# A change to a kernel

A Trainium2 kernel in raw Bass. Each change is traced through the code before it is run; then its result is given, and at the end why.

## The inputs

From the reference program:

~~~python
kernel_name = 'mk_recurrent_d2_jaxref_r8_3ac51d'
~~~

The reference program's inputs, by name, type and shape:

~~~text
L0_attn_x: float32 [8, 512, 128]
L0_attn_W: float32 [128, 384]
L0_attn_b: float32 [384]
L0_ffn_ln_g: float32 [128]
L0_ffn_ln_b: float32 [128]
L0_ffn_aw1: float32 [128, 512]
L0_ffn_ab1: float32 [512]
L0_ffn_aw2: float32 [512, 128]
L0_ffn_ab2: float32 [128]
L0_ffn_gate_w: float32 [128, 6]
L0_ffn_gate_b: float32 [6]
L0_ffn_ew1: float32 [6, 128, 256]
L0_ffn_eb1: float32 [6, 256]
L0_ffn_ew2: float32 [6, 256, 128]
L0_ffn_eb2: float32 [6, 128]
L0_ffn_gens: float32 [4, 128, 128]
L0_ffn_gc_w: float32 [256, 1]
L0_ffn_gc_b: float32 [1]
L1_attn_Mq: float32 [128, 512]
L1_attn_Mk: float32 [128, 512]
L1_attn_Mv: float32 [128, 128]
L1_ffn_Wg: float32 [128, 8]
L1_ffn_bg: float32 [8]
L1_ffn_W1: float32 [8, 128, 512]
L1_ffn_b1: float32 [8, 512]
L1_ffn_W2: float32 [8, 512, 128]
L1_ffn_b2: float32 [8, 128]
~~~

## The kernel

This version passes the check below. Parts that the changes do not touch are left out, as marked.

~~~python
import itertools
from contextlib import ExitStack
import concourse.bass as bass
from concourse import mybir
F32 = mybir.dt.float32
F32R = mybir.dt.float32r
ALU = mybir.AluOpType
ACT = mybir.ActivationFunctionType
AX = mybir.AxisListType
P = 128
EPS = 1e-5
BIG = 3.0e38
TAYLOR = 12
SQUARE = 4
def recurrent_d2_kernel(nc, x, W, b, ln_g, ln_b, aw1, ab1, aw2, ab2, gate_w, gate_b, ew1, eb1, ew2, eb2,
                        gens, gc_w, gc_b, Mq, Mk, Mv, Wg, bg, W1, b1, W2, b2, out):
    B, T, D = x.shape
    TT = T // P
    NT = B * TT
    AC = aw1.shape[1] // P
    E0, H0 = ew1.shape[0], ew1.shape[2]
    EC = H0 // P
    E1, H1 = W1.shape[0], W1.shape[2]
    HC = H1 // P
# ... lines 25 to 27 left out
    HT = T // HEADS
# ... lines 29 to 32 left out
    NTH = NT // 2
    NBH = 2 * NTH + E0 - 1
    NB0 = 2 * NBH
    DX = D + 1
    ROW_B, ROW_G, ROW_LB, ROW_AB1 = 0, 3, 4, 5
    ROW_EB1 = ROW_AB1 + AC
    ROW_B1 = ROW_EB1 + E0 * EC
    ROWS = ROW_B1 + E1 * HC
    with ExitStack() as ctx:
        def sb(name, shape, dt=F32):
            return ctx.enter_context(nc.sbuf_tensor(name, shape, dt))
        early = ctx.enter_context(ExitStack())
        def sbe(name, shape, dt=F32):
            return early.enter_context(nc.sbuf_tensor(name, shape, dt))
        def sem(name):
            return ctx.enter_context(nc.semaphore(name))
        x_all = sb("x_all", [P, NT, D])
# ... lines 50 to 56 left out
        xn_all = sb("xn_all", [P, NT, D])
# ... lines 58 to 72 left out
        pool_xy = sbe("pool_xy", [P, 2 * NTH * DX])
# ... lines 74 to 80 left out
        w_a2 = sbe("w_a2", [P, AC, DX])
        ab2_bc = sbe("ab2_bc", [P, DX])
# ... lines 83 to 103 left out
        w_u1 = sbe("w_u1", [P, AC * P])
# ... lines 105 to 108 left out
        lg2, tie, mo = (sbe(n, [P, NTH, E0]) for n in ("lg2", "tie", "mo"))
        m1, m2, mt, sl_f = (sbe(n, [P, NTH]) for n in ("m1", "m2", "mt", "sl_f"))
        dm, th, w1t, w2t = (sbe(n, [P, NT]) for n in ("dm", "th", "w1t", "w2t"))
        run0, off0, offo, gtk0, reset0 = (sbe(n, [P, E0, NTH]) for n in ("run0", "off0", "offo", "gtk0", "reset0"))
# ... lines 113 to 124 left out
        ld_w = sem("ld_w")
# ... lines 126 to 134 left out
        N_LD, N_LATE = 16 * 9, 16 * 7
# ... lines 136 to 153 left out
        def _(sp):
            xv = x.rearrange("b (t p) d -> p b t d", p=P)
            for i in range(B):
                sp.dma_start(x_all[:, i * TT:(i + 1) * TT, :], xv[:, i]).then_inc(ld_x[i], 16)
            sp.dma_start(w_gate[:, :], gate_w).then_inc(ld_gt, 16)
            sp.dma_start(gate_row[:, :], gate_b.partition_broadcast(P)).then_inc(ld_gt, 16)
            sp.dma_start(w_u1[:, :], aw1).then_inc(ld_w, 16)
            sp.dma_start(w_a2[:, :, 0:D], aw2.rearrange("(c p) d -> p c d", p=P)).then_inc(ld_w, 16)
            sp.dma_start(ab2_bc[:, 0:D], ab2.partition_broadcast(P)).then_inc(ld_w, 16)
            sp.dma_start(w_e1[:, :, :], ew1.rearrange("e d h -> d e h")).then_inc(ld_w, 16)
            sp.dma_start(w_e2[:, :, 0:D], ew2.rearrange("e (c p) d -> p (e c) d", p=P)).then_inc(ld_w, 16)
            sp.dma_start(eb2_sb[:, :], eb2).then_inc(ld_w, 16)
            sp.dma_start(gc_bc[:, 0, :], gc_w[0:D, :].rearrange("d a -> (d a)").partition_broadcast(P)).then_inc(ld_w, 16)
            sp.dma_start(gc_bc[:, 1, :], gc_w[D:2 * D, :].rearrange("d a -> (d a)").partition_broadcast(P)).then_inc(ld_w, 16)
            sp.dma_start(gcb_bc[:, :], gc_b.partition_broadcast(P)).then_inc(ld_w, 16)
# ... lines 169 to 176 left out
            for dst, n in ((x_half[0], NBH), (x_half[1], NBH), (x_sorted, NB)):
                sp.dma_start(dst.rearrange("(k p) d -> p k d", p=P),
                             zero[:, :].unsqueeze(1).broadcast_to([P, n, D])).then_inc(t_zf, 16)
# ... lines 180 to 200 left out
        def _(act):
# ... lines 202 to 205 left out
            act.dma_start(rows[ROW_AB1:ROW_AB1 + AC, :], rw(ab1)).then_inc(ld_r, 16)
# ... lines 207 to 219 left out
                mm = dve.bn_aggr(mv_st[par][:, t, :], bn[par][:, t, :])
            mm.then_inc(bn_ok, 1)
        @blk.vector
        def _(dve):
            for i in range(2):
                dve.wait_ge(ld_x[i], 16)
                statistics(dve, i, i, lambda t: x_all[:, i * TT + t, :])
        first = early.enter_context(ExitStack())
        def sbf(name, shape, dt=F32):
            return first.enter_context(nc.sbuf_tensor(name, shape, dt))
        scr = sbf("scr", [P, AC, D])
        xT = [sbf(f"xT{i}", [P, T]) for i in range(2)]
        qT = [sbf(f"qT{i}", [P, T]) for i in range(2)]
        kT = [sbf(f"kT{i}", [P, T]) for i in range(2)]
        va = [sbf(f"va{i}", [P, TT, D]) for i in range(2)]
        pr = [sbf(f"pr{i}", [P, T]) for i in range(2)]
        prT = [sbf(f"prT{i}", [P, T]) for i in range(2)]
        VBANK = (7, 3)
        nm0 = sbf("nm0", [P, 2])
        z0 = sbf("z0", [P, 2])
# ... lines 240 to 245 stand in the diff
        a_rt = sem("a_rt")
        a_rt_free = sem("a_rt_free")
        a_c = sem("a_c")
        a_dmr = sem("a_dmr")
        a_sl = sem("a_sl")
        a_ex = sem("a_ex")
        t_sc0 = [sem(f"t_sc0{i}") for i in range(2)]
        a_T = sem("a_T")
        a_xT = sem("a_xT")
        a_x2T = sem("a_x2T")
        a_qkv = sem("a_qkv")
        a_q = sem("a_q")
        a_v = sem("a_v")
        a_s = sem("a_s")
        a_dm = sem("a_dm")
        a_mx = sem("a_mx")
        a_p = sem("a_p")
        a_rz = sem("a_rz")
        a_pT = sem("a_pT")
        a_pTs = sem("a_pTs")
        a_o = sem("a_o")
        a_os = sem("a_os")
        @blk.gpsimd
        def _(pool):
            n = [0]
            def step(ins):
                ins.then_inc(st_pool, 1)
                n[0] += 1
                pool.wait_ge(st_pool, n[0])
            def scales(bt):
                par = bt % 2
                var = mv_st[par][:, :, 1]
                pool.wait_ge(bn_ok, bt + 1)
                if bt:
                    pool.wait_ge(st_ok, bt)
                step(pool.tensor_scalar(ve[:, :], var, EPS, None, ALU.add))
                pool.wait_ge(st_pool, n[0])
                pool.tensor_tensor(rs1[par][:, :], ve[:, :], half_neg[:, 0:TT], ALU.pow).then_inc(r1_ok, 1)
                pool.wait_ge(r1_ok, bt + 1)
                step(pool.tensor_tensor(ve[:, :], rs1[par][:, :], rs1[par][:, :], ALU.mult))
                step(pool.tensor_tensor(ve[:, :], ve[:, :], var, ALU.mult))
                step(pool.tensor_scalar(ve[:, :], ve[:, :], EPS, None, ALU.add))
                pool.tensor_tensor(rs2[par][:, :], ve[:, :], half_neg[:, 0:TT], ALU.pow).then_inc(st_ok, 1)
            def scatter(g):
                for slot_w in (slot1, slot2):
                    pool.indirect_dma_start(
                        out=x_half[g // NTH], out_offset=bass.IndirectOffsetOnAxis(ap=slot_w[:, g:g + 1], axis=0),
                        in_=xh[:, g, :], in_offset=None).then_inc(t_sc0[g // NTH], 16)
            scales(0)
            for bt in range(B):
                par = bt % 2
                pool.wait_ge(st_ok, bt + 1)
                for t in range(TT):
                    pool.wait_ge(a_xs, bt * TT + t + 1)
                    pool.tensor_tensor(xh[:, bt * TT + t, :], xn_all[:, bt * TT + t, :],
# ... lines 301 to 306 stand in the diff
                if bt == 1:
                    pool.memset(ones[:, :], 1.0).then_inc(t_cst, 1)
                    pool.memset(reset0[:, :, :], 1.0).then_inc(t_cst, 1)
                    pool.iota(thr[:, :], pattern=[[P, NT]], base=0, channel_multiplier=0,
                              allow_small_or_imprecise_dtypes=True).then_inc(t_cst, 1)
                    pool.iota(blk_no[:, :], pattern=[[1, NB]], base=0, channel_multiplier=0,
                              allow_small_or_imprecise_dtypes=True).then_inc(t_cst, 1)
                    pool.wait_ge(t_cst, 4)
                    pool.memset(reset0[:, :, 0:1], 0.0).then_inc(t_cst, 1)
                    pool.affine_select(out=tri[:, :], in_=ones[:, :], compare_op=ALU.is_gt, fill=0.0, base=0,
                                       pattern=[[1, P]], channel_multiplier=-1).then_inc(t_cst, 1)
                if bt == 5:
                    pool.wait_ge(a_sl, 1)
                    pool.wait_ge(t_zf, 16 * 3)
                if bt >= 5:
                    for g in range((bt - 5) * TT, (bt - 4) * TT):
                        scatter(g)
            for g in range(3 * TT, NTH):
                scatter(g)
            pool.wait_ge(a_sl, 2)
            for g in range(NTH, NT):
                scatter(g)
        ROUNDS = 2
        assert ROUNDS * (B - 2) == TAYLOR
        TURNED, SQUARED = TAYLOR, TAYLOR + 1
        e_done = lambda r: r + 1 if r <= SQUARED else SQUARED + 1 + 2 * (r - SQUARED)
        LAST = SQUARED + SQUARE + G - 1
        def phase1(eng, batch):
            for bt in range(B - 2):
                batch(bt, bt % 2, True, {1: [bt * ROUNDS], 8: [bt * ROUNDS + 1]})
            last_two(batch)
        def last_two(batch):
            batch(B - 2, 0, True, {1: [TURNED], 8: [SQUARED]})
            batch(B - 1, 1, False, {1: [SQUARED + 1], 3: [SQUARED + 2], 5: [SQUARED + 3], 7: [SQUARED + 4],
                                    8: [SQUARED + 5], 9: [SQUARED + 6]})
        @blk.tensor
        def _(pe):
            def turn_xs(bt, par):
                pe.wait_ge(a_xs, (bt + 1) * TT)
                pe.wait_ge(a_xT, bt + 1)
                for t in range(TT):
                    mm = pe.transpose(psum[0][:, t * P:(t + 1) * P], xn_all[:, bt * TT + t, :], ident[:, :])
                mm.then_inc(a_T, 1)
            def turn_xh(bt, par):
                pe.wait_ge(a_xh, (bt + 1) * TT)
# ... lines 352 to 354 left out
                mm.then_inc(a_T, 1)
# ... lines 356 to 387 left out
            def turn_weights(q):
                pe.wait_ge(a_v, B + 1)
                pe.wait_ge(a_rt_free, 2)
                if q == 0:
                    pe.wait_ge(ld_w, N_LD)
# ... lines 393 to 407 left out
            def ranks(h):
                pe.wait_ge(a_mo, h + 1)
                pe.wait_ge(t_cst, 6)
                for i, w in enumerate((tri, ones)):
                    mm = pe.matmul(psum[2][:, i * E0 * NTH:(i + 1) * E0 * NTH], w[:, :],
# ... lines 413 to 509 left out
            for q in range(2):
                for i in range(3):
                    e = 3 * q + i
                    mm = pe.matmul(psum[2 - q][:, i * DX:(i + 1) * DX], eb2T[:, e:e + 1].broadcast_to([P, P]),
# ... lines 514 to 516 left out
        def _(act):
# ... lines 518 to 521 left out
            def store_xT(bt, par):
                act.wait_ge(a_T, bt * 2 + 1 + 4)
# ... lines 524 to 526 left out
            def store_x2T(bt):
                act.wait_ge(a_T, bt * 2 + 2 + 4)
                act.activation(xn2T[:, bass.ds(bt * T, T)], psum[1][:, :], ACT.Identity, bias=col(ROW_LB),
                               scale=col(ROW_G)).then_inc(a_x2T, 1)
            def store_values(bt, t):
                act.wait_ge(a_rz, bt * TT + t + 3)
                act.wait_ge(a_o, bt * TT + t + 3)
                act.activation(s_all[:, bass.ds(bt * TT + t, 1), :].rearrange("p a d -> p (a d)"),
                               psum[VBANK[t % 2]][:, 0:P], ACT.Copy, scale=rz0[:, t % 2:t % 2 + 1]).then_inc(a_os, 1)
            store_x2T(0)
            def batch(bt, par, more, rounds):
                act.wait_ge(a_qkv, bt * 3 + 1)
                act.activation(qT[par][:, :], psum[2][:, :], ACT.Identity, bias=bqs[:, 0:1], scale=SC0)\
                    .then_inc(a_q, 1)
                act.wait_ge(a_qkv, bt * 3 + 2)
                act.activation(kT[par][:, :], psum[3][:, :], ACT.Identity, bias=col(ROW_B + 1), scale=1.0)\
                    .then_inc(a_q, 1)
                for t in range(TT):
# ... lines 545 to 547 left out
                    act.activation(pr[t % 2][:, 0:(t + 1) * P], psum[4 + t % 2][:, 0:(t + 1) * P], ACT.Exp,
                                   bias=nm0[:, t % 2:t % 2 + 1], scale=1.0,
# ... lines 550 to 564 left out
        def _(dve):
            dve.sem_inc(a_T, 4)
# ... lines 567 to 573 left out
            def norm(bt, par):
                dve.wait_ge(r1_ok, bt + 1)
                for t in range(TT):
                    g = bt * TT + t
                    dve.tensor_scalar(xn_all[:, g, :], x_all[:, g, :],
                                      mv_st[par][:, t, 0:1], rs1[par][:, t:t + 1],
                                      ALU.subtract, ALU.mult).then_inc(a_xs, 1)
            def store_round(r, bank):
                dve.wait_ge(e_mm, r + 2)
                if not isinstance(r, int) or r < TURNED:
                    dve.scalar_tensor_tensor(gE[:, :, :], groups(psum[bank][:, :]), coef[:, bass.ds(r, 1)],
                                             ident[:, :].unsqueeze(1).broadcast_to([P, G, D]),
                                             ALU.mult, ALU.add).then_inc(e_ev, 1)
# ... lines 587 to 594 left out
            def step(ins):
                ins.then_inc(a_c, 1)
                n_c[0] += 1
                dve.wait_ge(a_c, n_c[0])
            def store_gate(bt, at):
                dve.wait_ge(a_lgm, max(bt + 1, 2))
                dve.wait_ge(ld_gt, 32)
                dve.tensor_tensor(lg_all[:, bt * TT:(bt + 1) * TT, :],
                                  psum[2][:, at:at + TT * E0].rearrange("p (t e) -> p t e", t=TT),
                                  gate_row[:, :].unsqueeze(1).broadcast_to([P, TT, E0]), ALU.add).then_inc(a_lg, 1)
            over_e = lambda a: a.unsqueeze(2).broadcast_to([P, NTH, E0])
            over_t = lambda a: a.unsqueeze(2).broadcast_to([P, E0, NTH])
            flat0 = lambda a: a[:, :, :].rearrange("p e t -> p (e t)")
            def best(scores, m, oh):
                step(dve.tensor_reduce(m[:, :], scores, AX.X, ALU.max))
                step(dve.tensor_tensor(tie[:, :, :], scores, over_e(m[:, :]), ALU.is_equal))
                step(dve.tensor_tensor(tie[:, :, :], tie[:, :, :], rev[:, 0:1, 0:E0].broadcast_to([P, NTH, E0]), ALU.mult))
                step(dve.tensor_reduce(mt[:, :], tie[:, :, :], AX.X, ALU.max))
                step(dve.tensor_tensor(oh, tie[:, :, :], over_e(mt[:, :]), ALU.is_equal))
            def picks(h):
                half = slice(h * NTH, (h + 1) * NTH)
                dve.wait_ge(a_lg, (h + 1) * B // 2)
                best(lg_all[:, half, :], m1, oh1[:, half, :])
                step(dve.scalar_tensor_tensor(lg2[:, :, :], oh1[:, half, :], -BIG, lg_all[:, half, :], ALU.mult, ALU.add))
                best(lg2[:, :, :], m2, oh2[:, half, :])
                dve.tensor_tensor(mo[:, :, :], oh1[:, half, :], oh2[:, half, :], ALU.add).then_inc(a_mo, 1)
                dve.tensor_tensor(dm[:, half], m2[:, :], m1[:, :], ALU.subtract).then_inc(a_dmr, 1)
            def offsets(h):
                pre = psum[2][:, 0:E0 * NTH]
                tot = psum[2][:, E0 * NTH:2 * E0 * NTH]
                dve.wait_ge(a_rt, h + 1)
                dve.wait_ge(t_cst, 6)
                step(dve.tensor_tensor_scan(flat0(run0), flat0(reset0), tot, 0.0, ALU.mult, ALU.add))
                step(dve.tensor_tensor(flat0(off0), flat0(run0), tot, ALU.subtract))
                step(dve.tensor_tensor(flat0(off0), flat0(off0), pre, ALU.add))
                dve.tensor_copy(cnt0[:, :], run0[:, :, NTH - 1]).then_inc(a_rt_free, 1)
                dve.wait_ge(a_rt_free, h + 1)
            def first_blocks(h):
                step(dve.tensor_tensor(gtk0[:, :, :], over_t(cnt0[:, :]),
                                       thr[:, 0:NTH].unsqueeze(1).broadcast_to([P, E0, NTH]), ALU.is_gt))
                step(dve.tensor_reduce(nblk0[:, :], gtk0[:, :, :], AX.X, ALU.add))
                step(dve.tensor_tensor_scan(end0[:, :], ones[:, 0:E0], nblk0[:, :], 0.0, ALU.mult, ALU.add))
                step(dve.tensor_tensor(beg0[:, :], end0[:, :], nblk0[:, :], ALU.subtract))
                step(dve.tensor_scalar(beg0[:, :], beg0[:, :], float(P), None, ALU.mult))
            def slots(h):
                half = slice(h * NTH, (h + 1) * NTH)
                step(dve.tensor_tensor(off0[:, :, :], off0[:, :, :], over_t(beg0[:, :]), ALU.add))
                for oh, slot_w in ((oh1, slot1), (oh2, slot2)):
                    step(dve.tensor_tensor(offo[:, :, :], off0[:, :, :], oh[:, half, :].rearrange("p t e -> p e t"),
                                           ALU.mult))
# ... lines 645 to 649 left out
                step(dve.tensor_tensor(leb0[:, :, :], end0[:, :].unsqueeze(1).broadcast_to([P, NBH, E0]),
                                       blk_no[:, 0:NBH].unsqueeze(2).broadcast_to([P, NBH, E0]), ALU.is_le))
# ... lines 652 to 654 left out
            def weight_sums():
                dve.wait_ge(ld_w, N_LD)
                dve.wait_ge(aux_ok, 1)
                step(dve.tensor_tensor(scr[:, :, :], w_a2[:, :, 0:D], gc_bc[:, 0:1, :].broadcast_to([P, AC, D]), ALU.mult))
                dve.tensor_reduce(w_a2[:, :, D], scr[:, :, :], AX.X, ALU.add).then_inc(aux_ok, 1)
                dve.wait_ge(aux_ok, 2)
                step(dve.tensor_tensor(scr[:, 0, :], ab2_bc[:, 0:D], gc_bc[:, 0, :], ALU.mult))
                step(dve.tensor_reduce(gcb_half[:, :], scr[:, 0, :], AX.X, ALU.add))
                dve.tensor_scalar(gcb_half[:, :], gcb_half[:, :], gcb_bc[:, 0:1], 0.5, ALU.add, ALU.mult).then_inc(aux_ok, 1)
# ... lines 664 to 667 left out
            dve.tensor_scalar(bqs[:, :], col(ROW_B), SC0, None, ALU.mult).then_inc(cols_ok, 1)
            dve.wait_ge(cst, N_CST)
            dve.tensor_copy(gE[:, :, :], ident[:, :].unsqueeze(1).broadcast_to([P, G, D])).then_inc(g_ok, 1)
            dve.reciprocal(coef[:, :], coef[:, :]).then_inc(g_ok, 1)
            dve.wait_ge(e_mm, 1)
            dve.tensor_scalar(gAT[:, :, :], psum[4][:, :].rearrange("p (g d) -> p g d", g=G),
                              2.0 ** -SQUARE, None, ALU.mult).then_inc(g_ok, 1)
# ... lines 675 to 684 left out
            def batch(bt, par, more, rounds):
# ... lines 686 to 690 left out
                if bt + 2 < B:
                    dve.wait_ge(ld_x[bt + 2], 16)
                    statistics(dve, bt + 2, par, lambda t: x_all[:, (bt + 2) * TT + t, :])
                after(1)
                dve.wait_ge(a_qkv, bt * 3 + 3)
                dve.tensor_tensor(va[par][:, :, :], psum[2][:, :].rearrange("p (t d) -> p t d", t=TT),
                                  bv_bc[:, :].unsqueeze(1).broadcast_to([P, TT, D]), ALU.add).then_inc(a_v, 1)
# ... lines 698 to 753 left out
            dve.tensor_tensor(scr[:, 0, :], rot, gc_bc[:, 1, :], ALU.mult).then_inc(r_ev, 1)
# ... lines 755 to 760 left out
            for q in range(2):
                dve.wait_ge(r_mm, 5 + q)
                dve.tensor_tensor(b2x[:, 3 * q:3 * q + 3, :],
                                  psum[2 - q][:, 0:3 * DX].rearrange("p (i d) -> p i d", i=3),
                                  ab2_bc[:, :].unsqueeze(1).broadcast_to([P, 3, DX]), ALU.subtract).then_inc(w_ok, 1)
        first.close()
        NY, NW, LEAD = 6, 3, 3
        NU = 3
        CT = B * AC
        MBANK = (5, 6)
        ABANKS = ((4, 7), (5, 6))
        turns = sbe("turns", [P, 2 * P + 2 * NW * H0])
        take = lambda at, n: turns[:, at:at + n]
        xgT0 = [take(i * P, P) for i in range(2)]
        wst0 = [take(2 * P + i * H0, H0) for i in range(NW)]
        hT0 = [take(2 * P + (NW + i) * H0, H0) for i in range(NW)]
        ys0 = [sbe(f"ys0{i}", [P, DX]) for i in range(NY)]
        yg_first = sbe("yg_first", [P, 2 * NTH * DX])
        yg_half = [a.rearrange("p (t w d) -> p t w d", t=NTH, w=2) for a in (yg_first[:, :], pool_xy[:, :])]
        hid = [sbe(f"hid{i}", [P, T]) for i in range(NU)]
        rr = [take(i * T, T).rearrange("p (t d) -> p t d", t=TT) for i in range(2)]
        tanh_r = take(2 * T, T).rearrange("p (t d) -> p t d", t=TT)
# ... lines 783 to 789 stand in the diff
        o_ld = [sem(f"o_ld{i}") for i in range(NXG)]
        o_T = sem("o_T")
        o_Ts = sem("o_Ts")
        o_w = sem("o_w")
        o_up = sem("o_up")
        o_h = sem("o_h")
        o_dn = sem("o_dn")
        o_y = sem("o_y")
# ... lines 798 to 804 stand in the diff
        f_dn = sem("f_dn")
        f_c = sem("f_c")
        f_gz = sem("f_gz")
# ... lines 808 to 813 stand in the diff
        f_tr = sem("f_tr")
        f_q = sem("f_q")
        f_x1 = sem("f_x1")
        f_v3 = sem("f_v3")
        f_r3 = sem("f_r3")
        f_xs3 = sem("f_xs3")
        f_T3 = sem("f_T3")
        f_Ts3 = sem("f_Ts3")
        f_lg3 = sem("f_lg3")
        f_s3 = sem("f_s3")
        f_oh3 = sem("f_oh3")
        in_half = lambda h, t: yg_half[h][:, t % NTH, :, :]
        def expert_reader(eng, which):
            known = {}
            def expert(k):
                if k < NB0 and k not in known:
                    if k % NBH == 0:
                        eng.wait_ge(a_ex, k // NBH + 1)
                    _, (known[k],) = nc.values_load_multi_w_load_instructions(
                        ex0[0:1, k:k + 1], engines=[which], min_val=0, max_val=E0 - 1,
                        skip_runtime_bounds_check_because="the table is clipped to the number of experts")
                return known.get(k)
            return expert
        @blk.gpsimd
# ... lines 838 to 848 stand in the diff
                    pool.indirect_dma_start(
                        out=yg_half[h][:, g % NTH, w, :], out_offset=None, in_=y_half[h],
                        in_offset=bass.IndirectOffsetOnAxis(ap=slot_w[:, g:g + 1], axis=0)).then_inc(f_yg[g // TT], 16)
            def stored(blocks):
                for j in range(NY):
                    pool.wait_ge(o_st[j], 16 * ((blocks - 1 - j) // NY + 1))
            stored(NBH)
            for g in range(NTH):
                gather(g)
            pool.wait_ge(t_sc0[1], 16 * 2 * NTH)
            stored(NB0)
            def residual(bt):
                pool.wait_ge(f_u, bt + 1)
# ... lines 862 to 884 stand in the diff
            expert = expert_reader(pe, mybir.EngineType.PE)
            def turn_rows(k):
                pe.wait_ge(o_ld[k % NXG], 16 * (k // NXG + 1))
                if k:
                    pe.wait_ge(o_Ts, k)
                pe.transpose(psum[3][:, 0:P], xg0[k % NXG][:, :], ident[:, :]).then_inc(o_T, 1)
            def expert_up(k):
                pe.wait_ge(o_Ts, k + 1)
                pe.wait_ge(o_w, k + 1)
                if k == 1:
                    pe.wait_ge(w_ok, 6)
                if k > 1:
                    pe.wait_ge(o_h, k - 1)
                for c in range(EC):
                    mm = pe.matmul(psum[k % 2][:, c * P:(c + 1) * P], wst0[k % NW][:, c * P:(c + 1) * P], xgT0[k % 2][:, :],
                                   start=True, stop=True)
                mm.then_inc(o_up, 1)
            def expert_down(k):
                e = expert(k)
                pe.wait_ge(o_h, k + 1)
# ... lines 905 to 920 left out
            def up(c):
                bt, n = c // AC, c % AC
# ... lines 923 to 928 left out
            def down(c):
                bt, n = c // AC, c % AC
# ... lines 931 to 937 left out
                for t in range(TT):
                    dst = a[:, t * DX:(t + 1) * DX] if t < 3 else b_[:, 0:DX]
                    mm = pe.matmul(dst, hid[c % NU][:, t * P:(t + 1) * P], w_a2[:, n, :],
                                   start=(n == 0 and t in (0, 3)), stop=(n == AC - 1), skip_group_check=True)
                mm.then_inc(f_dn, 1)
            def next_T(bt):
                pe.wait_ge(f_xs3, bt + 1)
                pe.wait_ge(f_s3, bt) if bt else pe.wait_ge(o_Ts, NB0)
                for t in range(TT):
                    mm = pe.transpose(psum[3][:, t * P:(t + 1) * P], xn_all[:, bt * TT + t, :], ident[:, :])
                mm.then_inc(f_T3, 1)
            def next_scores(bt):
                pe.wait_ge(f_Ts3, bt + 1)
                for t in range(TT):
                    mm = pe.matmul(psum[3][:, t * E1:(t + 1) * E1], xn2T[:, bt * T + t * P:bt * T + (t + 1) * P], wg[:, :],
                                   start=True, stop=True)
                mm.then_inc(f_lg3, 1)
            pe.wait_ge(aux_ok, 3)
            pe.wait_ge(ld_late, N_LATE)
            up(0)
            up(1)
            for c in range(CT):
# ... lines 960 to 969 stand in the diff
                next_scores(bt)
        @blk.scalar
        def _(act):
            act.wait_ge(a_dmr, 2)
            act.activation(th[:, :], dm[:, :], ACT.Tanh, scale=0.5).then_inc(f_th, 1)
            expert = expert_reader(act, mybir.EngineType.Activation)
            for k in range(NB0):
                e = expert(k)
                expert(k + 1)
                act.wait_ge(o_up, k + 1)
                if k >= NW:
                    act.wait_ge(o_dn, k - NW + 1)
                for c in range(EC):
                    ins = act.activation(hT0[k % NW][:, c * P:(c + 1) * P], psum[k % 2][:, c * P:(c + 1) * P], ACT.Gelu,
                                         bias=cols[:, bass.ds(e * EC + (ROW_EB1 + c), 1)], scale=1.0)
                ins.then_inc(o_h, 1)
            def gelu(c):
                act.wait_ge(f_up, c + 1)
                if c >= NU:
                    act.wait_ge(f_dn, c - NU + 1)
                act.activation(hid[c % NU][:, :], psum[c % NU][:, :], ACT.Gelu, bias=col(ROW_AB1 + c % AC), scale=1.0)\
                    .then_inc(f_h, 1)
            def gate_tanh(bt):
                act.wait_ge(f_gz, bt + 1)
                act.wait_ge(aux_ok, 3)
                act.activation(gt[:, :], gz[:, :], ACT.Tanh, bias=gcb_half[:, 0:1], scale=0.5).then_inc(f_gt, 1)
                act.wait_ge(f_gt, bt + 1)
                if bt:
                    act.wait_ge(f_u, bt)
                act.activation(og[:, :], gt[:, :], ACT.Copy, bias=0.5, scale=-0.5).then_inc(f_og, 1)
                act.activation(gg[:, :], gt[:, :], ACT.Copy, bias=0.5, scale=0.5).then_inc(f_gg, 1)
            def first_part(bt):
                act.wait_ge(f_og, bt + 1)
                if bt > 1:
                    act.wait_ge(f_x1, bt - 1)
                a, b_ = (psum[i] for i in ABANKS[bt % 2])
                for t in range(TT):
                    src = a[:, t * DX:t * DX + D] if t < 3 else b_[:, 0:D]
                    ins = act.activation(rr[bt % 2][:, t, :], src, ACT.Copy, scale=og[:, t:t + 1])
                ins.then_inc(f_u, 1)
            def silu_tanh(bt):
                act.wait_ge(f_r, bt + 1)
# ... lines 1012 to 1017 stand in the diff
            gelu(0)
            for bt in range(B):
                gelu(bt * AC + 1)
                if bt > 1:
# ... lines 1022 to 1041 stand in the diff
            n_c = [0]
            def step(ins):
                ins.then_inc(f_c, 1)
                n_c[0] += 1
                dve.wait_ge(f_c, n_c[0])
            dve.wait_ge(ld_w, N_LD)
            dve.wait_ge(w_ok, 6)
            expert = expert_reader(dve, mybir.EngineType.DVE)
            def copy_weight(k):
                e = expert(k)
                if NW <= k <= LEAD + 1:
                    dve.wait_ge(o_up, k - NW + 1)
                dve.tensor_copy(wst0[k % NW][:, :], w_e1[:, bass.ds(e, 1), :].rearrange("p a h -> p (a h)")).then_inc(o_w, 1)
            def store_turned(k):
                dve.wait_ge(o_T, k + 1)
                if 1 < k <= LEAD:
                    dve.wait_ge(o_up, k - 1)
                dve.tensor_scalar(xgT0[k % 2][:, :], psum[3][:, 0:P], col(ROW_G), col(ROW_LB), ALU.mult, ALU.add)\
                   .then_inc(o_Ts, 1)
            def finish_block(k):
# ... lines 1062 to 1077 left out
            dve.tensor_scalar(w2t[:, :], th[:, :], 0.5, 0.5, ALU.mult, ALU.add)
            step(dve.tensor_scalar(w1t[:, :], th[:, :], -0.5, 0.5, ALU.mult, ALU.add))
            def gate_sums(bt):
                tiles = slice(bt * TT, (bt + 1) * TT)
                half = yg_half[bt * TT // NTH][:, bt * TT % NTH:bt * TT % NTH + TT, :, D]
                a, b_ = (psum[i] for i in ABANKS[bt % 2])
                dve.wait_ge(f_yg[bt], 16 * 2 * TT)
                dve.tensor_tensor(gz[:, :], half[:, :, 0], w1t[:, tiles], ALU.mult)
                step(dve.tensor_tensor(gz2[:, :], half[:, :, 1], w2t[:, tiles], ALU.mult))
                step(dve.tensor_tensor(gz[:, :], gz[:, :], gz2[:, :], ALU.add))
                dve.wait_ge(f_dn, (bt + 1) * AC)
                dve.tensor_tensor(gz[:, 0:3], gz[:, 0:3], a[:, 0:3 * DX].rearrange("p (t d) -> p t d", t=3)[:, :, D], ALU.add)
                dve.tensor_tensor(gz[:, 3:4], gz[:, 3:4], b_[:, D:DX], ALU.add).then_inc(f_gz, 1)
            def gate_scales(bt):
                tiles = slice(bt * TT, (bt + 1) * TT)
                dve.wait_ge(f_gg, bt + 1)
                dve.tensor_tensor(gw1[:, :], gg[:, :], w1t[:, tiles], ALU.mult)
                step(dve.tensor_tensor(gw2[:, :], gg[:, :], w2t[:, tiles], ALU.mult))
            def mix(bt):
                r = rr[bt % 2]
                dve.wait_ge(f_r0, bt + 1)
                for t in range(TT):
                    y = in_half(bt * TT // NTH, bt * TT + t)
                    ins = dve.scalar_tensor_tensor(r[:, t, :], y[:, 0, 0:D], gw1[:, t:t + 1], r[:, t, :], ALU.mult, ALU.add)
                step(ins)
                for t in range(TT):
                    y = in_half(bt * TT // NTH, bt * TT + t)
                    ins = dve.scalar_tensor_tensor(r[:, t, :], y[:, 1, 0:D], gw2[:, t:t + 1], r[:, t, :], ALU.mult, ALU.add)
                ins.then_inc(f_r, 1)
            def finish(bt):
                r = rr[bt % 2]
                dve.wait_ge(f_tr, bt + 1)
# ... lines 1110 to 1115 stand in the diff
                    ins = dve.bn_stats(bn3[:, t, :], x_all[:, bt * TT + t, :])
                step(ins)
                for t in range(TT):
# ... lines 1119 to 1130 stand in the diff
                                  bg_row[:, :].unsqueeze(1).broadcast_to([P, TT, E1]), ALU.add).then_inc(f_s3, 1)
            def next_route(a, b_):
                n = (b_ - a) * TT
                part = slice(a * TT, b_ * TT)
                d3 = lambda m: m.unsqueeze(2).broadcast_to([P, n, E1])
                dve.wait_ge(f_s3, b_)
                step(dve.tensor_reduce(mm3[:, part], sc3[:, part, :], AX.X, ALU.max))
                step(dve.tensor_tensor(tie3[:, part, :], sc3[:, part, :], d3(mm3[:, part]), ALU.is_equal))
                step(dve.tensor_tensor(tie3[:, part, :], tie3[:, part, :], rev[:, 0:1, :].broadcast_to([P, n, E1]), ALU.mult))
                step(dve.tensor_reduce(mt3[:, part], tie3[:, part, :], AX.X, ALU.max))
                dve.tensor_tensor(oh_all[:, part, :], tie3[:, part, :], d3(mt3[:, part]), ALU.is_equal).then_inc(f_oh3, 1)
            dve.memset(eps3[:, :], EPS).then_inc(f_c, 1)
            n_c[0] += 1
            dve.wait_ge(f_c, n_c[0])
            for bt in range(1, B + 3):
                if bt <= B:
                    gate_sums(bt - 1)
                if 2 <= bt <= B + 1:
                    finish(bt - 2)
                if bt <= B:
# ... lines 1151 to 1162 stand in the diff
        @blk.sync
        def _(sp):
            def load(k):
                if k in (0, NBH):
                    sp.wait_ge(t_sc0[k // NBH], 16 * 2 * NTH)
                if k >= NXG:
                    sp.wait_ge(o_T, k - NXG + 1)
                if k >= NY + LEAD:
                    sp.wait_ge(o_st[(k - LEAD) % NY], 16 * ((k - LEAD) // NY))
                sp.dma_start(xg0[k % NXG][:, :], x_half[k // NBH][k % NBH * P:(k % NBH + 1) * P, :]).then_inc(o_ld[k % NXG], 16)
            def store(k):
                sp.wait_ge(o_y, k + 1)
                sp.dma_start(y_half[k // NBH][k % NBH * P:(k % NBH + 1) * P, :], ys0[k % NY][:, :]).then_inc(o_st[k % NY], 16)
            for k in range(NXG - 1):
                load(k)
            for i in range(NB0 + LEAD):
                if i + NXG - 1 < NB0:
                    load(i + NXG - 1)
                if i >= LEAD:
                    store(i - LEAD)
# ... lines 1183 to 1217 left out
        part = lambda a, n: xn_all[:, a:a + n, :]
        row = lambda a, n=1: part(a, n).rearrange("p a d -> p (a d)")
        xg, xgT, ys = ([row(a), row(a + 1)] for a in (0, 2, 4))
        wst, hT = ([row(a, HC), row(a + HC, HC)] for a in (6, 6 + 2 * HC))
        yg, th3, ob = (part(i * TT, TT) for i in range(3))
# ... lines 1223 to 1295 left out
        def _(pool):
# ... lines 1297 to 1300 left out
            def sum_up(k, part):
                rows = bass.ds(k * TT, TT)
                if part == 0:
                    pool.wait_ge(g_th, k * 2 + 2)
                    pool.wait_ge(g_st, k * 16 + 16)
                    pool.tensor_tensor(ob[:, :, :], th3[:, :, :], yg[:, :, :], ALU.mult).then_inc(g_c, 1)
                elif part == 1:
                    pool.wait_ge(mb_free, turn_use(k * 2 + 1) + 1)
                    pool.wait_ge(g_c, k * 2 + 1)
                    pool.tensor_tensor(ob[:, :, :], ob[:, :, :], s1[:, rows, :], ALU.mult).then_inc(g_c, 1)
                else:
                    pool.wait_ge(g_c, k * 2 + 2)
                    pool.tensor_tensor(ob[:, :, :], ob[:, :, :], x_all[:, rows, :], ALU.add).then_inc(g_o, 1)
            def body(bt, kind, last):
                for n in range(ST):
                    if isinstance(bt, int) and bt < BEFORE:
# ... lines 1317 to 1319 left out
                        for g in range(min(now * 3 // 8, NT), min((now + 1) * 3 // 8, NT)):
                            pool.indirect_dma_start(
                                out=x_sorted, out_offset=bass.IndirectOffsetOnAxis(ap=slot[:, g:g + 1], axis=0),
                                in_=xn_all[:, g, :], in_offset=None).then_inc(t_sc, 16)
                    if kind == SUMS and n in (2, ST // 2 + 2):
                        pool.wait_ge(g_sl, (bt - 4) * 2 + n // (ST // 2) + 1)
                    if n % 2 == 0:
# ... lines 1327 to 1332 left out
                        pool.tensor_tensor(vs[s][:, :, :],
                                           vt[bt % 2][:, n // 2 % TT, :, :].rearrange("p j d -> p (j d)")
                                           .unsqueeze(1).broadcast_to([P, 2, D]),
                                           rz[:, 2 * s:2 * s + 2].unsqueeze(2).broadcast_to([P, 2, D]),
                                           ALU.mult).then_inc(n_vs, 1)
# ... lines 1338 to 1360 left out
            for part in range(3):
                sum_up(B - 1, part)
# ... lines 1363 to 1477 left out
        def _(act):
# ... lines 1479 to 1494 left out
            def body(bt, kind, last):
                def tanh_y(k):
                    act.wait_ge(g_y, (k + 1) * 16 * TT)
                    act.wait_ge(g_o, k + 1)
                    act.activation(th3[:, :, :], yg[:, :, :], ACT.Tanh, scale=0.5).then_inc(g_th, 1)
                    act.wait_ge(g_th, k * 2 + 1)
                    act.activation(th3[:, :, :], th3[:, :, :], ACT.Copy, bias=0.5, scale=0.5).then_inc(g_th, 1)
                for i in range(IT):
# ... lines 1503 to 1510 left out
                    for ab in range(2):
                        if ab and i % 2 == 0 and (bt, i) in use_no:
                            store_pair(use_no[bt, i], MIXED[i][1], bt + 1)
                        act.activation(pb[s + ab][:, :], psum[score_banks(k) + ab], ACT.Exp,
                                       bias=nmx[:, s + ab:s + ab + 1], scale=1.0,
# ... lines 1516 to 1518 left out
            def make(stage, k, par):
# ... lines 1520 to 1523 left out
                elif stage == UP:
# ... lines 1525 to 1527 left out
                    for c in range(HC // 2):
                        ins = act.activation(hT[par][:, c * P:(c + 1) * P], up_part(par, c), ACT.Relu,
                                             bias=cols[:, bass.ds(e * HC + (ROW_B1 + c), 1)], scale=1.0)
                    ins.then_inc(m_h, 1)
# ... lines 1532 to 1534 left out
        def _(dve):
# ... lines 1536 to 1540 left out
            def then(ins):
                ins.then_inc(t_c, 1)
                made[0] += 1
                dve.wait_ge(t_c, made[0])
            per_e = lambda a: a.unsqueeze(2).broadcast_to([P, E1, NT])
# ... lines 1546 to 1549 left out
            def counts():
                then(dve.tensor_tensor_scan(et(run), et(reset), tot, 0.0, ALU.mult, ALU.add))
                then(dve.tensor_tensor(et(off), et(run), tot, ALU.subtract))
                then(dve.tensor_tensor(et(off), et(off), pre, ALU.add))
                then(dve.tensor_copy(cnt[:, :], run[:, :, NT - 1]))
                then(dve.tensor_tensor(gtk[:, :, :], per_e(cnt[:, :]),
                                       thr[:, :].unsqueeze(1).broadcast_to([P, E1, NT]), ALU.is_gt))
            def first_blocks():
                then(dve.tensor_reduce(nblk[:, :], gtk[:, :, :], AX.X, ALU.add))
                then(dve.tensor_tensor_scan(end[:, :], ones[:, 0:E1], nblk[:, :], 0.0, ALU.mult, ALU.add))
                then(dve.tensor_tensor(beg[:, :], end[:, :], nblk[:, :], ALU.subtract))
                then(dve.tensor_scalar(beg[:, :], beg[:, :], float(P), None, ALU.mult))
            def slots():
                then(dve.tensor_tensor(off[:, :, :], off[:, :, :], per_e(beg[:, :]), ALU.add))
                then(dve.tensor_tensor(off[:, :, :], off[:, :, :], oh_all[:, :, :].rearrange("p t e -> p e t"),
                                       ALU.mult))
                then(dve.tensor_reduce(slot_f[:, :], off[:, :, :].rearrange("p e t -> p t e"), AX.X, ALU.add))
                dve.tensor_copy(slot[:, :], slot_f[:, :]).then_inc(t_slot, 1)
            def block_experts():
                then(dve.tensor_tensor(leb[:, :, :], end[:, :].unsqueeze(1).broadcast_to([P, NB, E1]),
                                       blk_no[:, :].unsqueeze(2).broadcast_to([P, NB, E1]), ALU.is_le))
# ... lines 1571 to 1573 left out
            def store_v(u, bt):
# ... lines 1575 to 1578 left out
                for r in range(2):
                    for e in range(2):
                        ins = dve.tensor_copy(dst[r * HT:(r + 1) * HT, :, :, e, :],
                                              src[e * HT:(e + 1) * HT, :, :, r, :])
                ins.then_inc(mb_free, 1)
# ... lines 1584 to 1587 left out
            def take_heads(u, g):
# ... lines 1589 to 1591 left out
                for half in range(2):
                    for j in range(2):
                        ins = dve.tensor_copy(tiles[half * HT:(half + 1) * HT, g % 2, :, :, j, :],
                                              src[j * HT:(j + 1) * HT, half, :, :, j, :])
                ins.then_inc(mb_free, 1)
# ... lines 1597 to 1631 left out
            def make(stage, k, par):
                if stage == UP:
# ... lines 1634 to 1636 left out
                    for c in range(HC // 2, HC):
                        ins = dve.tensor_scalar(hT[par][:, c * P:(c + 1) * P], up_part(par, c),
                                                cols[:, bass.ds(e * HC + (ROW_B1 + c), 1)], 0.0, ALU.add, ALU.max)
                    ins.then_inc(m_h2, 1)
# ... lines 1641 to 1704 left out
~~~

## The check

Each version is built for the chip and then run in the instruction-level simulator with its race detector on. The run must end, and the outputs must be finite and agree with the reference within bounds. A version can fail by a data race, a semaphore race, a deadlock, NaN or inf, wrong values, a read of memory that it has not written, or a refusal by the build. The simulator fills memory that was never written with NaN and refuses most reads of bytes that still belong to an earlier tile. The race detector takes semaphore waits and drains, with what follows from them, as order. Queue order serves between TensorE's matmuls and transposes, except in the row-tile case below; on another engine it does not order a compute instruction's write after an earlier compute instruction's read, whatever the distance. It also counts as data races, when nothing orders them, two engines on one PSUM bank and 32-partition quadrant, reads included; two matmuls from different row tiles of one tiling mode into one bank and quadrant; and two Pool instructions in which different Q7 cores both read or both write the same 16 partitions, the cores being counted from each operand's start partition. A wait on an engine's compute instruction covers its earlier compute instructions. Most reads of SBUF or PSUM bytes last written under another tensor's name are refused, padding included.

## Change 1, to the kernel above

~~~diff
--- before.py
+++ after.py
@@ -240,6 +240,7 @@
         rz0 = sbf("rz0", [P, 2])
         a_xs = sem("a_xs")
         a_xh = sem("a_xh")
+        f_xa = sem("f_xa")
         a_lgm = sem("a_lgm")
         a_lg = sem("a_lg")
         a_mo = sem("a_mo")
@@ -301,6 +302,13 @@
                                        rs2[par][:, t:t + 1].broadcast_to([P, D]), ALU.mult).then_inc(a_xh, 1)
                 if bt + 1 < B:
                     scales(bt + 1)
+                if 2 <= bt <= 5:
+                    pool.wait_ge(ld_w, N_LD)
+                    for i in range(bt * 2 - 4, bt * 2 - 2):
+                        pool.wait_ge(a_T, i * 2 + 1 + 4)
+                        part = xn_all[:, i * TT:(i + 1) * TT, :]
+                        pool.tensor_tensor(part, part, ab2_bc[:, 0:D].unsqueeze(1).broadcast_to([P, TT, D]), ALU.add)\
+                            .then_inc(f_xa, 1)
                 if bt == 0:
                     pool.memset(zero[:, :], 0.0).then_inc(t_z, 1)
                     pool.memset(ab2_bc[:, D:DX], 0.0).then_inc(aux_ok, 1)
@@ -783,7 +791,7 @@
         gz, gz2, gt, gg, og, gw1, gw2 = (sbe(n, [P, TT]) for n in ("gz", "gz2", "gt", "gg", "og", "gw1", "gw2"))
         sc3, tie3 = (sbe(n, [P, NT, E1]) for n in ("sc3", "tie3"))
         mm3, mt3 = (sbe(n, [P, NT]) for n in ("mm3", "mt3"))
-        ve3, r3, eps3 = (sbe(n, [P, TT]) for n in ("ve3", "r3", "eps3"))
+        ve3, r3, nb3, eps3 = (sbe(n, [P, TT]) for n in ("ve3", "r3", "nb3", "eps3"))
         bn3 = sbe("bn3", [P, TT, 6])
         mv3 = sbe("mv3", [P, TT, 2])
         mq_ok = sem("mq_ok")
@@ -798,7 +806,6 @@
         o_st = [sem(f"o_st{i}") for i in range(NY)]
         f_th = sem("f_th")
         f_w = sem("f_w")
-        f_xa = sem("f_xa")
         f_yg = [sem(f"f_yg{i}") for i in range(B)]
         f_up = sem("f_up")
         f_h = sem("f_h")
@@ -808,6 +815,7 @@
         f_gt = sem("f_gt")
         f_og = sem("f_og")
         f_gg = sem("f_gg")
+        f_nb = sem("f_nb")
         f_u = sem("f_u")
         f_r0 = sem("f_r0")
         f_r = sem("f_r")
@@ -838,11 +846,6 @@
         def _(pool):
             pool.wait_ge(ld_late, N_LATE)
             pool.tensor_scalar(mq[:, :], mq[:, :], SC1, None, ALU.mult).then_inc(mq_ok, 1)
-            pool.wait_ge(ld_w, N_LD)
-            for bt in range(B):
-                part = xn_all[:, bt * TT:(bt + 1) * TT, :]
-                pool.tensor_tensor(part, part, ab2_bc[:, 0:D].unsqueeze(1).broadcast_to([P, TT, D]), ALU.add)\
-                    .then_inc(f_xa, 1)
             def gather(g):
                 h = g // NTH
                 for w, slot_w in enumerate((slot1, slot2)):
@@ -862,23 +865,23 @@
                 pool.wait_ge(f_xa, bt + 1)
                 pool.tensor_tensor(rr[bt % 2][:, :, :], rr[bt % 2][:, :, :], xn_all[:, bt * TT:(bt + 1) * TT, :], ALU.add)\
                     .then_inc(f_r0, 1)
-            def new_x(bt):
-                pool.wait_ge(f_q, bt + 1)
-                xb = x_all[:, bt * TT:(bt + 1) * TT, :]
-                pool.tensor_tensor(xb, xb, rr[bt % 2][:, :, :], ALU.add).then_inc(f_x1, 1)
             def power(bt):
                 pool.wait_ge(f_v3, bt + 1)
+                if bt:
+                    pool.wait_ge(f_xs3, bt)
                 pool.tensor_tensor(r3[:, :], ve3[:, :], half_neg[:, 0:TT], ALU.pow).then_inc(f_r3, 1)
-            for bt in range(B + 2):
-                if 2 <= bt:
-                    new_x(bt - 2)
-                if 1 <= bt <= B:
+            for g in range(4):
+                gather(NTH + g)
+            for bt in range(1, B + 2):
+                first = 4 + (0, 2, 4, 6, 8, 9, 11)[bt - 1] if bt < B else NTH
+                if bt <= B:
                     residual(bt - 1)
+                if first < NTH:
+                    gather(NTH + first)
                 if 2 <= bt:
                     power(bt - 2)
-                if bt < 6:
-                    for g in range(NTH + (0, 4, 7, 10, 12, 14)[bt], NTH + (4, 7, 10, 12, 14, 16)[bt]):
-                        gather(g)
+                if first + 1 < NTH and bt != 5:
+                    gather(NTH + first + 1)
         @blk.tensor
         def _(pe):
             pe.wait_ge(a_os, B * TT + 2)
@@ -960,10 +963,10 @@
                 bt, n = c // AC, c % AC
                 if c + 2 < CT:
                     up(c + 2)
-                if n == 0 and bt > 2:
+                if n == 2 and bt > 2:
                     next_T(bt - 3)
                 down(c)
-                if n == 1 and bt > 2:
+                if n == 3 and bt > 2:
                     next_scores(bt - 3)
             for bt in range(B - 3, B):
                 next_T(bt)
@@ -1012,6 +1015,13 @@
                 if bt:
                     act.wait_ge(f_q, bt)
                 act.activation(tanh_r[:, :, :], rr[bt % 2][:, :, :], ACT.Tanh, scale=0.5).then_inc(f_tr, 1)
+            def next_norm(bt):
+                act.wait_ge(f_nb, bt + 1)
+                act.wait_ge(f_r0, bt + 1)
+                for t in range(TT):
+                    ins = act.activation(xn_all[:, bt * TT + t, :], x_all[:, bt * TT + t, :], ACT.Identity,
+                                         bias=nb3[:, t:t + 1], scale=r3[:, t:t + 1])
+                ins.then_inc(f_xs3, 1)
             def next_store(bt):
                 act.wait_ge(f_T3, bt + 1)
                 act.activation(xn2T[:, bt * T:(bt + 1) * T], psum[3][:, :], ACT.Copy).then_inc(f_Ts3, 1)
@@ -1022,20 +1032,25 @@
                     silu_tanh(bt - 2)
                 if bt:
                     gate_tanh(bt - 1)
+                if bt:
+                    first_part(bt - 1)
+                if bt > 2:
+                    next_norm(bt - 3)
+                gelu(bt * AC + 2)
+                gelu(bt * AC + 3)
                 if bt > 2:
                     next_store(bt - 3)
-                if bt:
-                    first_part(bt - 1)
-                gelu(bt * AC + 2)
-                gelu(bt * AC + 3)
                 if bt + 1 < B:
                     gelu(bt * AC + 4)
             silu_tanh(B - 2)
             gate_tanh(B - 1)
+            first_part(B - 1)
+            next_norm(B - 3)
             next_store(B - 3)
-            first_part(B - 1)
+            next_norm(B - 2)
             silu_tanh(B - 1)
             next_store(B - 2)
+            next_norm(B - 1)
             next_store(B - 1)
         @blk.vector
         def _(dve):
@@ -1110,6 +1125,9 @@
                 step(dve.scalar_tensor_tensor(r[:, :, :], tanh_r[:, :, :], 1.0, r[:, :, :], ALU.add, ALU.mult))
                 dve.scalar_tensor_tensor(r[:, :, :], r[:, :, :], 0.5, s_all[:, bt * TT:(bt + 1) * TT, :],
                                          ALU.mult, ALU.mult).then_inc(f_q, 1)
+                dve.wait_ge(f_q, bt + 1)
+                xb = x_all[:, bt * TT:(bt + 1) * TT, :]
+                dve.tensor_tensor(xb, xb, r[:, :, :], ALU.add).then_inc(f_x1, 1)
             def next_stats(bt):
                 dve.wait_ge(f_x1, bt + 1)
                 for t in range(TT):
@@ -1119,12 +1137,11 @@
                     ins = dve.bn_aggr(mv3[:, t, :], bn3[:, t, :])
                 step(ins)
                 dve.tensor_tensor(ve3[:, :], mv3[:, :, 1], eps3[:, :], ALU.add).then_inc(f_v3, 1)
-            def next_norm(bt):
+            def next_shift(bt):
                 dve.wait_ge(f_r3, bt + 1)
-                for t in range(TT):
-                    ins = dve.tensor_scalar(xn_all[:, bt * TT + t, :], x_all[:, bt * TT + t, :], mv3[:, t, 0:1], r3[:, t:t + 1],
-                                            ALU.subtract, ALU.mult)
-                ins.then_inc(f_xs3, 1)
+                if bt:
+                    dve.wait_ge(f_xs3, bt)
+                dve.scalar_tensor_tensor(nb3[:, :], mv3[:, :, 0], -1.0, r3[:, :], ALU.mult, ALU.mult).then_inc(f_nb, 1)
             def next_scores(bt):
                 dve.wait_ge(f_lg3, bt + 1)
                 dve.tensor_tensor(sc3[:, bt * TT:(bt + 1) * TT, :], psum[3][:, 0:TT * E1].rearrange("p (t e) -> p t e", t=TT),
@@ -1151,12 +1168,12 @@
                     gate_scales(bt - 1)
                 if 2 <= bt <= B + 1:
                     next_stats(bt - 2)
+                if bt <= B:
+                    mix(bt - 1)
+                if 2 <= bt <= B + 1:
+                    next_shift(bt - 2)
                 if 3 <= bt:
                     next_scores(bt - 3)
-                if 2 <= bt <= B + 1:
-                    next_norm(bt - 2)
-                if bt <= B:
-                    mix(bt - 1)
                 if bt == B + 1:
                     next_route(0, B - 1)
             next_route(B - 1, B)
~~~

### Trace

1. Hunks, in order.
 - f_xa is declared in the early phase instead of the late one.
 - The Pool main loop gains, for 2 <= bt <= 5, a wait on ld_w, waits on a_T and in-place adds of ab2_bc to xn_all, each with f_xa += 1.
 - nb3 [P, TT] is added, and the late f_xa declaration goes.
 - Semaphore f_nb is added.
 - The late Pool block loses its ld_w wait and its B adds.
 - new_x leaves Pool. power gains a wait on f_xs3. The gathers and the loop are reordered.
 - PE moves next_T to n == 2 and next_scores to n == 3.
 - ACT gains next_norm (x_all, nb3, r3 to xn_all) and a new order.
 - DVE's finish gains the x_all add. next_norm becomes next_shift. mix moves ahead of next_shift and next_scores.

2. Sizes. "assert ROUNDS * (B - 2) == TAYLOR" with 2 and 12 gives B = 8. psum[0] takes TT slices of 128 columns and one bank holds 512 fp32, and the tail ABANKS uses t < 3 plus t = 3, so TT = 4. Then NT = 32 and NTH = 16.

3. The new adds. "for i in range(bt * 2 - 4, bt * 2 - 2)" gives i = 0, 1 at bt = 2; 2, 3 at bt = 3; 4, 5 at bt = 4; 6, 7 at bt = 5. In total f_xa reaches 8, as residual(7) needs. The question is whether each i is available when Pool asks for it.

4. The wait is "pool.wait_ge(a_T, i * 2 + 1 + 4)". DVE starts the count with "dve.sem_inc(a_T, 4)". turn_xs and turn_xh each add 1 per batch, and store_xT and store_x2T wait for bt*2+1+4 and bt*2+2+4. So the threshold for i means turn_xs(i) is done. The lines that order the turns are left out, but those two thresholds fix two increments a batch.

5. First trip, bt = 2. Pool has issued xh for batches 0 to 2 and scales(3). i = 0 needs 5 and i = 1 needs 7; both turns rest on r1_ok 1 and 2, long given. The write follows PE's read by a_T. It also follows Pool's own read of xn_all for xh, because scales(3) waits on st_pool for instructions later in the queue, and such a wait covers the earlier ones. ld_w >= N_LD brings in ab2_bc[:, 0:D]; its nine loads come from SP. This trip is sound.

6. Middle trip, bt = 3: i = 2, 3, needing 9 and 11. Batch 3 has been read for xh in this trip and scales(4) follows. turn_xs(3) rests on norm(3), which rests on r1_ok >= 4, given in trip 2. Sound as well.

7. bt = 4: i = 4 needs 13, which is available. i = 5 needs 15, so turn_xs(5), hence norm(5), hence r1_ok >= 6. scales(5) ran just before in this trip, so that wait can be met. But xh for batch 5 is read only in trip 5, through "pool.tensor_tensor(xh[:, bt * TT + t, :], xn_all[:, bt * TT + t, :],". That read would now see xn_all + ab2, a wrong value. Between the add on batch 5 and this read, the waits are st_ok >= 6 and a_xs, both given before the add; no wait covers the add. This is a read after write on Pool with no semaphore between, though the bytes are the same partitions and so the same Q7 cores.

8. bt = 5: i = 6 needs 17. turn_xs(6) needs a_xs >= 28, from norm(6), which needs r1_ok >= 7. scales(6) is called in this trip ahead of the add, so it can be met. It also needs turn_xh(5), whose a_xh >= 24 is issued in this trip.

9. i = 7 needs 19. turn_xs(7) runs "pe.wait_ge(a_xs, (bt + 1) * TT)", that is a_xs >= 32. The last four increments come from norm(7), which runs "dve.wait_ge(r1_ok, bt + 1)", that is r1_ok >= 8. r1_ok rises once per scales call. Calls made by Pool so far: scales(0) before the loop, then scales(1) to scales(6) in trips 0 to 5, seven in all. scales(7) is issued in trip 6, behind this wait on the same queue.

10. Can a_T reach 19 otherwise? turn_xh(6) needs a_xh >= 28, and Pool's xh for batch 6 also belongs to trip 6; a_xh stands at 24. Available increments: 4 at the start, turn_xs(0) to (6) = 7, turn_xh(0) to (5) = 6, total 17. The wait wants 19. The cycle is Pool waits on PE, PE on DVE, DVE on Pool's scales(7). No timing opens it.

11. The remaining places. ACT's next_norm waits f_nb (after f_x1, f_v3 and f_r3) and f_r0, so residual's read of xn_all precedes the overwrite. Its operands are SBUF with [P, 1] bias and scale, which the Trainium skill's ScalarE page allows; Identity computes x*r3 + nb3 with nb3 = -mean*r3.

12. power's overwrite of r3 waits f_xs3 >= bt, after ACT's read and, through f_nb, DVE's. nb3 is rewritten after the same f_xs3. next_stats overwrites mv3 after finish's steps, which cover the earlier next_shift. x_all's add in finish waits f_q; first_part's reuse of rr waits f_x1. No fault found there.

13. Late order: residual(bt-1) waits f_u, which ACT gives in first_part(bt-1) ahead of next_norm(bt-3); next_norm(bt-3) needs power(bt-3) and next_shift(bt-3), which Pool and DVE reach one trip earlier. PE's next_T at n == 2 has its f_xs3 before gelu(bt*AC+2). No cycle there.

14. Weighing. The stop at i = 7 follows from printed counts, 17 against 19, on every schedule. The unordered read of batch 5 in step 7 comes slightly earlier and may be reported as a data race; its values would also be wrong, but no output would be reached. The run is forecast to hang with Pool in trip 5 waiting for a_T >= 19, and a race report is the second possibility.

Verdict before the run: it deadlocks (chance of passing: 3 in 100).

### Result

The version failed with a data race.

~~~text
RaceCondition: Single-core race (core 0)
READ(xn_all) without proper synchronization with prior op WRITE(xn_all) which is Pool instruction #89, but this READ is only synchronized with Pool instructions through #87.
Prior Instruction I-296 :  PL TensorTensor wait:S[a_T]>=15 out=[dt.float32@xn_all_set+2560:[[4096, 128], [1, 512]]] in=[dt.float32@xn_all_set+2560:[[4096, 128], [1, 512]], dt.float32@ab2_bc_set:[[129, 128], [0, 4], [1, 128]]] op=AluOpType.add  update:S[f_xa]++1
Current Instruction I-299 :  PL TensorTensor wait:S[a_xs]>=21 out=[dt.float32@pool_xy_set+2560:[[4128, 128], [1, 128]]] in=[dt.float32@xn_all_set+2560:[[4096, 128], [1, 128]], dt.float32@rs21_set:[[4, 128], [0, 128]]] op=AluOpType.mult  update:S[a_xh]++1
~~~

## Trying a fix

Step 7 names it: the prior write, waiting for `a_T` >= 15 at offset 2560, is the add for i = 5; the current read, waiting for `a_xs` >= 21, is `xh` of tile 20. Steps 9 and 10 hold too, so i must trail the trip.

~~~diff
--- before.py
+++ after.py
@@ -303,7 +303,8 @@
                 if bt + 1 < B:
                     scales(bt + 1)
-                if 2 <= bt <= 5:
+                if bt >= 4:
                     pool.wait_ge(ld_w, N_LD)
-                    for i in range(bt * 2 - 4, bt * 2 - 2):
+                    pool.wait_ge(a_xh, (bt + 1) * TT)
+                    for i in range(bt * 2 - 8, bt * 2 - 6):
                         pool.wait_ge(a_T, i * 2 + 1 + 4)
                         part = xn_all[:, i * TT:(i + 1) * TT, :]
~~~

Trips 4 to 7 now add batches 0 to 7, never beyond the current trip. The `a_xh` wait covers every `xh` read issued so far, which trip 7 needs because no `scales` follows it. All `scales` calls that `a_T` >= 19 needs are issued by then. The risks are an unprinted dependence of PE's last turn on Pool's scatters, and a late-phase fault hidden so far; both look smaller than the cure. Chance of passing: 86 in 100.

The patched version passed the check.

The pass confirms the cure: the xh reads precede the adds of their batch, and the counts can be met. "so i must trail the trip" is too strict: i = 7 is added in trip 7, so i must not exceed the trip. The `a_xh` wait is needed only in trip 7. The patch gives up the adds of trips 2 and 3; trips 6 and 7 now hold adds ahead of their scatters. It was not run on a chip.

## Why change 1 failed

The rule comes from the check and its message: a Pool read needs a wait or an explicit drain that covers the earlier Pool write. Before the change the adds stood in the late Pool block, behind every xh read. A wait alone would quiet the message but leave xh of batch 5 formed from xn + ab2; the patch moves each add behind the xh reads of its batch.

The hang has its own rule: a wait must not need an increment that its own queue issues only later.

On a chip. The first version would be harmed (not run): in program order xh would be formed from xn + ab2. The GPSIMD page states staleness only for partitions that another core wrote; here both operands cover the same partitions, so the likely outcome is the wrong sum. The same version would also reach an unmeetable a_T >= 19.

The trace in hindsight. Step 14 ranked the two faults wrongly. It put the hang first and said that the read "may be reported", although the printed program fixes the order of the two Pool instructions and no schedule supplies the missing wait. The xh reads of trip 5 stand before the wait for i = 7 in that same trip, so the race is met first. Step 8 checks only the count for i = 6 and misses that this add, too, stands ahead of the xh reads of its batch, which belong to trip 6.

The hang of steps 9 and 10 recounts correctly, but no run shows it. The patched version does not have it: the add for i = 7 comes in trip 7, when scales(7) and every xh have been issued.

To carry over. When an in-place update is moved into a loop on the same queue that also reads the old values, list for each index the trip of the write and the trip of the last such read, keep the write behind that read with a wait that covers it, and rank a certain unordered pair above a hang whose wait stands later on that queue.
